# Value projection packed across batches into three full-height matmul groups, with the attention-value product contracting over all 128 partitions

A Trainium2 kernel in Tile, reviewed for correctness before it was run.

## The reference

~~~python
import numpy as np
import jax
import jax.numpy as jnp
def _softmax(x, axis=-1):
    return jax.nn.softmax(x, axis=axis)
def _gelu(x):
    return jax.nn.gelu(x, approximate=True)
def _silu(x):
    return jax.nn.silu(x)
def _sigmoid(x):
    return jax.nn.sigmoid(x)
def _layernorm(x, axis=-1, eps=1e-05):
    m = jnp.mean(x, axis=axis, keepdims=True)
    v = jnp.var(x, axis=axis, keepdims=True)
    return (x - m) / jnp.sqrt(v + eps)
def _scatter_add(tgt, idx, src, axis=0):
    return tgt.at[idx].add(src)
def _segment_sum(src, seg, n):
    return jax.ops.segment_sum(src, seg, n)
kernel_name = 'mk_xattn_seq_d1_seqx_r2_da25b8'
def setup_inputs(seed: int=0):
    np.random.seed(seed)
    _w = jnp.asarray
    def _rec_inputs():
        import jax
        import jax.numpy as jnp
        _rk = jax.random.key(seed)
        x = -0.0002928 + 1 * jax.random.normal(jax.random.fold_in(_rk, 1), (4, 2048, 512), jnp.float32)
        _lenS = 2048 - jax.random.randint(jax.random.fold_in(_rk, 7), (4,), 0, max(1, 2048 // 4) + 1, jnp.int32)
        _lenS2 = 77 - jax.random.randint(jax.random.fold_in(_rk, 8), (4,), 0, max(1, 77 // 4) + 1, jnp.int32)
        _ctx_1024P = jax.random.normal(jax.random.fold_in(_rk, 11), (4, 16, 512), jnp.float32)
        _ctx_1024c = jax.random.dirichlet(jax.random.fold_in(_rk, 511), 0.3 * jnp.ones((16,), jnp.float32), (4, 77))
        _ctx_1024t = jnp.einsum('bsk,bkd->bsd', _ctx_1024c, _ctx_1024P)
        _ctx_1024t = _ctx_1024t * jax.lax.rsqrt(jnp.mean(jnp.square(_ctx_1024t)) + 1e-12) * 0.953939
        ctx_1024 = -1.39393e-06 + 0.999914 * (_ctx_1024t + 0.3 * jax.random.normal(jax.random.fold_in(_rk, 611), (4, 77, 512), jnp.float32))
        _validS = jnp.arange(2048)[None, :] < _lenS[:, None]
        _validS2 = jnp.arange(77)[None, :] < _lenS2[:, None]
        _causal = jnp.tril(jnp.ones((2048, 2048), dtype=bool))
        mask_BxSxS2_bk1 = jnp.broadcast_to(_validS2[:, None, :], (4, 2048, 77))
        return (x, ctx_1024, mask_BxSxS2_bk1)
    x, ctx_1024, mask_BxSxS2_bk1 = _rec_inputs()
    def _L0_xattn_setup():
        import jax, jax.numpy as jnp
        import numpy as np
        B, S, D, H = (2, 1024, 512, 16)
        HD = D // H
        EPS = 1e-05
        key = jax.random.key(seed)
        ks = jax.random.split(key, 9)
        q = jax.random.normal(ks[0], (B, S, D), dtype=jnp.float32)
        k = jax.random.normal(ks[1], (B, S, D), dtype=jnp.float32)
        v = jax.random.normal(ks[2], (B, S, D), dtype=jnp.float32)
        sc = 1.0 / np.sqrt(D)
        wq = jax.random.normal(ks[3], (D, D), dtype=jnp.float32) * sc
        wk = jax.random.normal(ks[4], (D, D), dtype=jnp.float32) * sc
        wv = jax.random.normal(ks[5], (D, D), dtype=jnp.float32) * sc
        wo = jax.random.normal(ks[6], (D, D), dtype=jnp.float32) * sc
        gamma = jnp.ones((D,), dtype=jnp.float32)
        beta = jnp.zeros((D,), dtype=jnp.float32)
        causal = ~jnp.tril(jnp.ones((S, S), dtype=bool))
        mask = jnp.broadcast_to(causal, (B, S, S))
        return {'q': q, 'k': k, 'v': v, 'wq': wq, 'wk': wk, 'wv': wv, 'wo': wo, 'gamma': gamma, 'beta': beta, 'mask': mask}
    _L0_xattn_all = _L0_xattn_setup()
    _L0_xattn_in = {k: v for k, v in _L0_xattn_all.items() if k in ('wq', 'wk', 'wv', 'wo', 'gamma', 'beta')}
    del _L0_xattn_all
    return {'x': x, 'ctx_1024': ctx_1024, 'mask_BxSxS2_bk1': mask_BxSxS2_bk1, 'L0_xattn_wq': _L0_xattn_in['wq'], 'L0_xattn_wk': _L0_xattn_in['wk'], 'L0_xattn_wv': _L0_xattn_in['wv'], 'L0_xattn_wo': _L0_xattn_in['wo'], 'L0_xattn_gamma': _L0_xattn_in['gamma'], 'L0_xattn_beta': _L0_xattn_in['beta']}
def reference(x, ctx_1024, mask_BxSxS2_bk1, L0_xattn_wq, L0_xattn_wk, L0_xattn_wv, L0_xattn_wo, L0_xattn_gamma, L0_xattn_beta):
    import jax
    import jax.numpy as jnp
    def _L0_xattn_ref(q, k, v, wq, wk, wv, wo, gamma, beta, mask):
        import jax, jax.numpy as jnp
        import numpy as np
        B, S, D, H = (2, 1024, 512, 16)
        HD = D // H
        EPS = 1e-05
        Bq, Lq, _ = q.shape
        Lk = k.shape[1]
        qs = (q @ wq).reshape(Bq, Lq, H, HD).transpose(0, 2, 1, 3)
        ks_ = (k @ wk).reshape(Bq, Lk, H, HD).transpose(0, 2, 1, 3)
        vs = (v @ wv).reshape(Bq, Lk, H, HD).transpose(0, 2, 1, 3)
        scores = jnp.einsum('bhqd,bhkd->bhqk', qs, ks_) / jnp.sqrt(jnp.float32(HD))
        scores = jnp.where(mask[:, None, :, :], -jnp.inf, scores)
        attn_w = jax.nn.softmax(scores, axis=-1)
        attn = jnp.einsum('bhqk,bhkd->bhqd', attn_w, vs)
        attn = attn.transpose(0, 2, 1, 3).reshape(Bq, Lq, H * HD)
        out = attn @ wo + q
        mu = jnp.mean(out, axis=-1, keepdims=True)
        var = jnp.mean((out - mu) ** 2, axis=-1, keepdims=True)
        return (out - mu) / jnp.sqrt(var + EPS) * gamma + beta
    x = _L0_xattn_ref(x, ctx_1024, ctx_1024, L0_xattn_wq, L0_xattn_wk, L0_xattn_wv, L0_xattn_wo, L0_xattn_gamma, L0_xattn_beta, mask_BxSxS2_bk1)
    return x
_drawn_inputs = setup_inputs
def setup_inputs(seed=0):
    import zlib
    import numpy as np
    out = dict(_drawn_inputs(seed))
    spreads = {'L0_xattn_gamma': (1.0, 0.2), 'L0_xattn_beta': (0.0, 0.1)}
    factors = {}
    for name, (base, spread) in spreads.items():
        noise = np.random.default_rng([zlib.crc32(name.encode()), seed]).standard_normal(out[name].shape)
        drawn = base * np.exp(spread * noise) if base else spread * noise
        out[name] = jnp.asarray(drawn.astype(out[name].dtype))
    for name, factor in factors.items():
        out[name] = (out[name] * factor).astype(out[name].dtype)
    return out
~~~

## The kernel before

This version passed the check below.

~~~python
import contextlib
from contextlib import ExitStack
import concourse.bass as bass
import concourse.tile as tile
from concourse import mybir
from concourse._compat import with_exitstack
F32 = mybir.dt.float32
F32R = mybir.dt.float32r
BF16 = mybir.dt.bfloat16
U8 = mybir.dt.uint8
AF = mybir.ActivationFunctionType
ALU = mybir.AluOpType
AX = mybir.AxisListType
PSUM = bass.MemoryType.PSUM
P = 128
D = 512
H = 16
HD = 32
NK = 77
TAIL_K = 19
NK2 = NK + TAIL_K
NP = H // 2
PW = 160
GH = 4
NG = H // GH
HEADS = [GH * g + j for j in range(GH) for g in range(NG)]
NC_D = D // P
BLK = 256
GRP = 2 * BLK
MASKED = -3.0e38
EPS = 1.0e-5
WARM = 10
NPB = 3
KSCALE = 1.0 / HD**0.5
LATE = 48
CUT = 27
ORDER = """
S54 i31 O49 x50 T54.0 T54.3 e54.0 T54.2 T54.1 e54.3 q58 S55 +49 k47 j31 x51 Q59 t53 e54.1 T55.1 P26.4s e54.2 T55.2
P26.6s P26.9g s49 V25 P26.1s k46 T55.0 x52 u49 e55.2 P26.8s q59 T55.3 P26.5s P26.7g S56 a25.0 r54 P26.10s y49 e55.1
Q63 P26.11s T56.1 n54 T56.0 P26.3s a25.1 e55.0 b25.0 b25.1 f47 t54 e55.3 S57 O51 q63 e56.0 r55 T56.3 n55 w47 T56.2
e56.3 x53 T57.0 T57.1 S58 e57.0 f46 T57.3 O48 t55 e56.2 T57.2 P27.4s e57.1 P27.5g z49 P26.0s P27.10g +51 Q61 w46
e56.1 P26.2g T58.3 P27.6s P27.3g +48 P27.7g P27.8a r56 s48 n56 e57.3 Q62 T58.0 x54 P27.0s s51 e58.0 P27.2s u48 T58.2
w49 T58.1 e58.3 Q60 q61 y48 e57.2 x55 t56 P27.9s e58.2 P27.11s S59 q60 P27.1s r57 q62 V26 n57 e58.1 T59.3 T59.1 r58
X50 T59.0 a26.0 n58 T59.2 e59.0 t57 S60 e59.1 O50 b26.0 P28.3g P28.8s z48 P28.9g a26.1 P28.6s e59.2 T60.1 P28.0g w48
T60.3 P28.2g P28.4s T60.0 e59.3 P28.10s V27 b26.1 P28.11s s50 O52 r59 a27.1 y50 e60.1 T60.2 n59 t58 a27.0 e60.2 S61
b27.1 u50 t59 e60.3 X53 u51 T61.1 P29.10s O53 e60.0 P29.11g b27.0 P28.5s P29.2g T61.0 x56 P28.7a P29.9g +52 P28.1s
e61.1 T61.3 P29.6s x57 S62 s53 P29.7s e61.0 P29.5s O55 T61.2 P29.0s r60 y53 e61.2 P29.3s x58 x59 T62.2 n60 T62.0
P29.1s e61.3 T62.3 S63 T62.1 u53 P29.8a t60 V28 e62.3 P29.4g x60 x61 z50 X54 r61 w50 +55 e62.2 n61 T63.1 X56 T63.0
a28.1 O54 e62.0 s52 t61 u52 e63.1 b28.1 x62 x63 P30.8g P30.7s V29 a28.0 y52 P30.2g P30.10a P30.4s b28.0 P30.0g P30.6s
P30.5a y51 P30.3g O56 z53 P30.11g P30.1s e62.1 T63.2 P30.9g z52 a29.0 r62 a29.1 z51 X57 e63.0 T63.3 n62 w51 w52 s54
O57 e63.2 b29.1 h63.0 b29.0 m63.0 e63.3 t62 u54 V30 h63.1 U62.8s s56 m63.1 U62.9s s57 O59 a30.0 U62.0s u56 U62.4a t63
w53 a30.1 U62.5g U62.2s y54 U63.0a U63.11g U62.10s y56 U62.1g O58 U62.11s U63.1a s55 u57 U63.4s U62.6a U62.7s b30.1
U63.10g z54 U62.3s U63.8a U63.9g b30.0 X60 U63.6g U63.5a U63.7s y55 O61 w54 +59 u55 U63.2s +58 U63.3s z55 y57 w55 O60
s58 s59 u58 +61 u59 s61 W62 y58 W63 c62 s60 u61 X62 c63 d62 u60 d63 O62 y61 y60 z57 y59 X63 z56 z58 O63 z59 z60 s62
w60 z61 s63 u62 w61 w58 w59 y62 w57 u63 w56 y63 z62 z63 w62 w63
"""
@with_exitstack
def xattn_layernorm(
    ctx: ExitStack,
    tc: tile.TileContext,
    x: bass.AP,
    xT: bass.AP,
    xT0: bass.AP,
    ctxT: bass.AP,
    mask: bass.AP,
    wq: bass.AP,
    wk: bass.AP,
    wv: bass.AP,
    wo: bass.AP,
    gamma: bass.AP,
    beta: bass.AP,
    out: bass.AP,
):
    nc = tc.nc
    NB = mask.shape[0]
    TPB = mask.shape[2]
    NT = NB * TPB
    NBLK = NT // 2
    ctx.enter_context(tc.manual_schedule())
    const = ctx.enter_context(tc.tile_pool(name="const", bufs=1))
    sb = ctx.enter_context(tc.tile_pool(name="sb", bufs=2))
    ps = ctx.enter_context(tc.tile_pool(name="ps", bufs=8, space=PSUM))
    def bank(name):
        return ps.tile([P, 512], F32, tag="mm", name=name)
    const.tile([P, 96], F32, name="pad")
    wqh = const.tile([P, NC_D, D], F32R, name="wqh")
    wql = const.tile([P, NC_D, D], F32R, name="wql")
    woh = const.tile([P, NC_D, D], F32R, name="woh")
    wol = const.tile([P, NC_D, D], F32R, name="wol")
    kct = const.tile([P, NG, NB, NK2], F32, name="kct")
    vsb = const.tile([NK2, NB, D], F32, name="vsb")
    gam = const.tile([P, D], F32, name="gam")
    bet = const.tile([P, D], F32, name="bet")
    small = const.tile([P, 128], F32, name="small")
    ident = const.tile([P, D // 2], F32, name="ident")
    warm = ident.bitcast(BF16)
    ident = ident[:, :P]
    mhalf, mneg, gates = small[:, 0:2], small[:, 2:4], small[:, 4:5]
    pbuf = [const.tile([P, NP, PW], F32, name=f"pbuf{i}") for i in range(NPB)]
    vm = small[:NK2, 64:128].rearrange("p (a r) -> p a r", a=2)
    stage_a = sb.tile([P, 2, NC_D, D], F32, tag="PT", name="stage_a")
    stage_b = sb.tile([P, 2, NC_D, D], F32, tag="PT", name="stage_b")
    ctx_f = sb.tile([P, NC_D, NB, NK2], F32, tag="B", name="ctx_f")
    ctx_h = sb.tile([P, NC_D, NB, NK2], F32R, tag="B", name="ctx_h")
    wvh = [sb.tile([P, D], F32R, tag="o", bufs=8, name=f"wvh{c}") for c in range(NC_D)]
    wv2 = [sb.tile([P, 2, D], F32R, tag=t, name=f"wvl{t}") for t in ("AH", "AL")]
    wvl = [wv2[c // 2][:, c % 2] for c in range(NC_D)]
    ctx_2 = [sb.tile([P, 2, NB, NK2], F32R, tag=t, name=f"ctx_l{t}") for t in ("AH", "AL")]
    ctx_s = [[ctx_h[:, c], ctx_2[c // 2][:, c % 2]] for c in range(NC_D)]
    def wview(w, c):
        return w[c * P : (c + 1) * P, :]
    def split(hi, lo, src):
        nc.scalar.copy(hi, src)
        nc.vector.tensor_tensor(lo, src, hi.bitcast(F32), ALU.subtract)
    def keys_of(h):
        return slice(TAIL_K, NK2) if h % 2 == 0 else slice(0, NK)
    fx, gx, qd, qp, bat, pts = {}, {}, {}, {}, {}, {}
    scs, nmax, sums, bts, at, pas = {}, {}, {}, {}, {}, {}
    od, pos, mvs, rns, vd, ris, ends = {}, {}, {}, {}, {}, {}, []
    def load_xT(g, c):
        fx[g, c] = sb.tile([P, 2, GRP], F32, tag="xtf", name=f"xtf_{g}_{c}")
        nc.sync.dma_start(fx[g, c], xT[g, :, c : c + 2])
    def cast_xT(g, c):
        if g not in gx:
            gx[g] = [sb.tile([P, NC_D, GRP], F32R, tag=t, name=f"{t}_{g}") for t in ("xth", "xtl")]
        nc.scalar.copy(gx[g][0][:, c : c + 2], fx[g, c])
    def split_xT(g, c):
        h, l = (a[:, c : c + 2] for a in gx[g])
        nc.gpsimd.tensor_tensor(l, fx.pop((g, c)), h.bitcast(F32), ALU.subtract)
    def q_rows(pq, m, g, rs):
        h, l = gx[g]
        n = 0
        for c in range(NC_D):
            for w, r in ((wqh, h), (wqh, l), (wql, h)):
                nc.tensor.matmul(pq, w[:, c, m * P : (m + 1) * P], r[:, c, rs], start=(n == 0), stop=(n == 11))
                n += 1
    def q_visit(g, m):
        if g not in qd:
            qd[g] = sb.tile([P, NG, GRP], F32, tag="q", name=f"q_{g}")
        pq = qp[g, m] = bank(f"pq_{g}_{m}")
        if g:
            q_rows(pq, m, g, slice(0, GRP))
        else:
            for i in range(2):
                q_rows(pq[:, i * BLK : (i + 1) * BLK], m + i, 0, slice(BLK, GRP))
    def q_evac(g, m):
        pq = qp.pop((g, m))
        if g:
            nc.vector.tensor_copy(qd[g][:, m, :], pq)
        else:
            nc.vector.tensor_copy(qd[0][:, m : m + 2, BLK:], pq.rearrange("p (m r) -> p m r", m=2))
    def keys_part(pks, m, cs):
        for c in cs:
            n = 0
            for w, i in ((woh, 0), (woh, 1), (wol, 0)):
                nc.tensor.matmul(
                    pks[m][:, : NB * (NK + 1)],
                    w[:, c, m * P : (m + 1) * P],
                    ctx_s[c][i][:, :, : NK + 1],
                    start=(c == 0 and n == 0),
                    stop=(c == NC_D - 1 and n == 2),
                )
                n += 1
    def keys_evac(pks, m):
        for i, eng in ((m, nc.scalar), (m + 1, nc.vector)):
            pk = pks[i][:, : NB * (NK + 1)].rearrange("p (b k) -> p b k", b=NB)[:, :, :NK]
            for dst, src in ((kct[:, i, :, TAIL_K:], pk), (kct[:, i, :, :TAIL_K], pk[:, :, NK - TAIL_K :])):
                if eng is nc.scalar:
                    eng.activation(dst, src, AF.Copy, scale=KSCALE)
                else:
                    eng.tensor_scalar(dst, src, KSCALE, None, ALU.mult)
    def value_rows():
        vi = sb.tile([NK2, 2, 32], F32, tag="o", bufs=8, name="vi")
        for q0 in range(0, NK2, 32):
            for a, (z0, z1) in enumerate(((NK, NK2), (NK - TAIL_K, NK))):
                nc.vector.memset(vi[q0 : q0 + 32, a], 1.0)
                lo, hi = max(z0, q0), min(z1, q0 + 32)
                if lo < hi:
                    nc.vector.memset(vi[q0 : q0 + 32, a, lo - q0 : hi - q0], 0.0)
        nc.vector.transpose(vm, vi)
    def values(b):
        pv = bank(f"pv_{b}")
        n = 0
        for c in range(NC_D):
            for i, v in ((0, wvh), (0, wvl), (1, wvh)):
                nc.tensor.matmul(pv[:NK2, :], ctx_s[c][i][:, b, :], v[c], start=(n == 0), stop=(n == 11))
                n += 1
        vd[b] = pv
    def values_evac(b):
        pv = vd.pop(b)[:NK2].rearrange("p (q a d) -> p q a d", a=2, d=HD)
        for a in range(2):
            nc.vector.tensor_scalar(
                vsb[:, b].rearrange("p (q a d) -> p q a d", a=2, d=HD)[:, :, a], pv[:, :, a], vm[:, a, 0:1], None, ALU.mult
            )
    def load_wv():
        for c in range(NC_D):
            nc.sync.dma_start(stage_b[:, 0, c], wview(wv, c))
            nc.gpsimd.dma_start(wvh[c], wview(wv, c))
    def gate(src):
        nc.gpsimd.tensor_copy(gates, src)
    def split_wv():
        for c in range(NC_D):
            nc.vector.tensor_tensor(wvl[c], stage_b[:, 0, c], wvh[c].bitcast(F32), ALU.subtract)
    def load_wo():
        for c in range(NC_D):
            nc.sync.dma_start(stage_b[:, 1, c], wview(wo, c))
        nc.gpsimd.dma_start(woh, wo.rearrange("(c p) e -> p c e", p=P))
        nc.sync.dma_start(gam, gamma.to_broadcast((P, D)))
        nc.sync.dma_start(bet, beta.to_broadcast((P, D)))
    def split_wo(c):
        nc.vector.tensor_tensor(wol[:, c], stage_b[:, 1, c], woh[:, c].bitcast(F32), ALU.subtract)
    def load_mask(b):
        m8 = sb.tile([P, TPB, NK], U8, tag="m8", bufs=1, name=f"m8_{b}")
        nc.sync.dma_start(m8, mask[b])
        mb = sb.tile([P, TPB, NK2], BF16, tag="mb", name=f"mb_{b}")
        nz = sb.tile([P, TPB], F32, tag="nz", name=f"nz_{b}")
        bat[b] = (mb, nz, m8)
    def mask_bias(b, ts=slice(0, TPB)):
        mb, nz, m8 = bat[b]
        nc.vector.tensor_scalar(mb[:, ts, TAIL_K:], m8[:, ts], MASKED, None, ALU.mult)
        nc.vector.tensor_scalar(mb[:, ts, :TAIL_K], m8[:, ts, NK - TAIL_K :], MASKED, None, ALU.mult)
    def mask_nan(b):
        mb, nz, m8 = bat[b]
        nc.vector.tensor_reduce(nz, m8, AX.X, ALU.min)
        nc.vector.tensor_scalar(nz, nz, 3.0e38, 10.0, ALU.mult, ALU.mult)
        nc.vector.tensor_scalar(nz, nz, 0.0, EPS, ALU.mult, ALU.add)
    def scores(t):
        qs = qd[t // 4]
        nmax[t] = sb.tile([P, H], F32, tag="nm", bufs=3, name=f"nm_{t}")
        sums[t] = sb.tile([P, H], F32, tag="sum", bufs=3, name=f"sum_{t}")
        sc = scs[t] = [bank(f"sc_{t}_{j}") for j in range(GH)]
        for g in range(NG):
            for half in range(0, P, P // 2):
                for j in range(GH):
                    q = slice(HD * j, HD * (j + 1))
                    r0 = (t % 4) * P + half
                    nc.tensor.matmul(
                        sc[j][half : half + P // 2, g * NK : (g + 1) * NK],
                        qs[q, g, r0 : r0 + P // 2],
                        kct[q, g, t // TPB, keys_of(j)],
                        start=True,
                        stop=True,
                    )
    def maxima(t, lo, hi):
        pb = pbuf[t % NPB]
        mb = bat[t // TPB][0]
        nm = nmax[t]
        for h in HEADS[lo:hi]:
            g, j = divmod(h, GH)
            nc.vector.tensor_tensor_reduce(
                pb[:, h // 2, (h % 2) * NK : (h % 2 + 1) * NK],
                scs[t][j][:, g * NK : (g + 1) * NK],
                mb[:, t % TPB, keys_of(h)],
                -1.0,
                3.0e38,
                ALU.add,
                ALU.min,
                accum_out=nm[:, h : h + 1],
            )
    def exps(t, lo, hi):
        pb = pbuf[t % NPB]
        for h in HEADS[lo:hi]:
            nc.scalar.activation(
                pb[:, h // 2, (h % 2) * NK : (h % 2 + 1) * NK],
                pb[:, h // 2, (h % 2) * NK : (h % 2 + 1) * NK],
                AF.Exp,
                bias=nmax[t][:, h : h + 1],
                scale=-1.0,
                accum_out=sums[t][:, h : h + 1],
            )
    def recip(t):
        ris[t] = sb.tile([P, H], F32, tag="ri", bufs=3, name=f"ri_{t}")
        nc.vector.reciprocal(ris[t], sums[t])
    def normalise(t):
        pv = pbuf[t % NPB][:, :, : 2 * NK].rearrange("p q (a k) -> p q a k", a=2)
        rv = ris[t].rearrange("p (q a) -> p q a", a=2)[:, :, :, None]
        nc.gpsimd.tensor_tensor(pv, pv, rv.to_broadcast((P, NP, 2, NK)), ALU.mult)
    def half_view(ap, r):
        return ap.rearrange("p (g r a) -> p g r a", r=2, a=2)[:, :, r]
    def recip_half(t, r):
        if t not in ris:
            ris[t] = sb.tile([P, H], F32, tag="ri", bufs=3, name=f"ri_{t}")
        nc.vector.reciprocal(half_view(ris[t], r), half_view(sums[t], r))
    def normalise_half(t, r):
        pv = pbuf[t % NPB].rearrange("p (g r) w -> p g r w", r=2)[:, :, r, : 2 * NK]
        pv = pv.rearrange("p g (a k) -> p g a k", a=2)
        rv = half_view(ris[t], r)[:, :, :, None]
        nc.gpsimd.tensor_tensor(pv, pv, rv.to_broadcast((P, NG, 2, NK)), ALU.mult)
    def transp(t):
        b, tt = divmod(t, 2)
        if b not in bts:
            bts[b] = sb.tile([P, 5, 2 * NP * 32], F32, tag="B", name=f"B_{b}")
        if b < NBLK - 1:
            bt = bts[b].rearrange("p c (q t r) -> p c q t r", q=NP, t=2)[:, :, :, tt, :]
        else:
            bt = bts[b].rearrange("p c (t q r) -> p c q t r", q=NP, t=2)[:, :, :, tt, :]
        nc.vector.transpose(
            bt.rearrange("p c q r -> p q c r"),
            pbuf[t % NPB].rearrange("p q (c r) -> p q c r", c=5),
        )
    def regroup_part(b, n, queue, cols=slice(0, 2 * NP * 32)):
        if b not in pts:
            pts[b] = sb.tile([P, 4, 2, 2 * NP * 32], F32, tag="PT", name=f"PT_{b}")
        c, i = divmod(n, 4)
        bt = bts[b][32 * i : 32 * i + 32, :, cols]
        src = bt[:, 2:3].to_broadcast((32, 2, cols.stop - cols.start)) if c == 2 else bt[:, c : c + 4 : 3]
        queue.dma_start(pts[b][32 * c : 32 * c + 32, i, :, cols], src)
    def regroup(b):
        for n in range(12):
            regroup_part(b, n, nc.sync)
    def regroup_tile(t, n, queue):
        tt = t % 2
        regroup_part(t // 2, n, queue, slice(tt * NP * 32, (tt + 1) * NP * 32))
    def av(b):
        pt = pts[b].rearrange("p i a (q t r) -> p i a q t r", q=NP, t=2)
        for i in range(2):
            pas[b, i] = bank(f"pa_{b}_{i}")
        for g in range(NG):
            for j in range(GH):
                h = g * GH + j
                nc.tensor.matmul(
                    pas[b, g // 2][HD * j : HD * (j + 1), (g % 2) * BLK : (g % 2 + 1) * BLK],
                    vsb[:, 2 * b // TPB, HD * h : HD * (h + 1)],
                    pt[:NK2, :, h % 2, h // 2].rearrange("p i t r -> p t i r"),
                    start=True,
                    stop=True,
                )
    def av_tile(t):
        b, tt = divmod(t, 2)
        pt = pts[b].rearrange("p i a (t q r) -> p i a t q r", q=NP, t=2)
        pas[b, tt] = bank(f"pa_{b}_{tt}")
        for g in range(NG):
            for j in range(GH):
                h = g * GH + j
                nc.tensor.matmul(
                    pas[b, tt][HD * j : HD * (j + 1), g * P : (g + 1) * P],
                    vsb[:, t // TPB, HD * h : HD * (h + 1)],
                    pt[:NK2, :, h % 2, tt, h // 2],
                    start=True,
                    stop=True,
                )
    def at_part(b, k, i, by_tile):
        if by_tile:
            return at[b][k][:, :, i * P : (i + 1) * P], pas[b, i].rearrange("p (m r) -> p m r", m=NG)
        return at[b][k][:, 2 * i : 2 * i + 2], pas[b, i].rearrange("p (m r) -> p m r", m=2)
    def av_hi(b, i, by_tile=False):
        if b not in at:
            at[b] = [sb.tile([P, NG, BLK], F32R, tag=t, name=f"{t}_{b}") for t in ("AH", "AL")]
        nc.scalar.copy(*at_part(b, 0, i, by_tile))
    def av_lo(b, i, by_tile=False):
        hv, pv = at_part(b, 0, i, by_tile)
        nc.vector.tensor_tensor(at_part(b, 1, i, by_tile)[0], pv, hv.bitcast(F32), ALU.subtract)
    def load_x(t):
        if t < NT - 8:
            od[t] = sb.tile([P, D], F32, tag="o", bufs=8, name=f"o_{t}")
        elif t < NT - 4:
            if not ends:
                ends.append(sb.tile([P, NC_D, GRP], F32R, tag="xth", name="o_end").bitcast(F32))
            od[t] = ends[0][:, t % 4]
        else:
            if t % 2 == 0:
                ends.append(sb.tile([P, 2, GRP], F32, tag="xtf", name=f"o_end_{t}"))
            od[t] = ends[-1][:, t % 2]
        nc.sync.dma_start(od[t], x[t * P : (t + 1) * P, :])
    def resid(t):
        pos[t] = bank(f"po_{t}")
        nc.tensor.matmul(pos[t], ident, od[t], start=True, stop=False)
    def o_proj(t):
        b, tt = divmod(t, 2)
        rs = slice(tt * P, tt * P + P)
        ah, al = at[b]
        first = t not in pos
        if first:
            pos[t] = bank(f"po_{t}")
        for c in range(NC_D):
            for n, (a, w) in enumerate(((ah, woh), (ah, wol), (al, woh))):
                nc.tensor.matmul(
                    pos[t],
                    a[:, c, rs],
                    w[:, c, :],
                    start=(first and c == 0 and n == 0),
                    stop=(c == NC_D - 1 and n == 2),
                )
    def residual(t):
        nc.vector.tensor_tensor(od[t], pos.pop(t), od[t], ALU.add)
    def moments(t):
        b, tt = divmod(t, 2)
        st = sb.tile([P, 6], F32, tag="st", bufs=3, name=f"st_{t}")
        nc.vector.bn_stats(st, od[t])
        if tt == 0:
            mvs[b] = sb.tile([P, 2, 2], F32, tag="mv", bufs=3, name=f"mv_{b}")
            rns[b] = sb.tile([P, 2, 2], F32, tag="rn", bufs=3, name=f"rn_{b}")
        mv, rn = mvs[b], rns[b]
        nc.vector.bn_aggr(mv[:, tt, :], st)
        nz = bat[t // TPB][1]
        if tt == 1:
            k = (t - 1) % TPB
            nc.gpsimd.tensor_tensor(rn[:, 0, :], mv[:, :, 1], nz[:, k : k + 2], ALU.add)
            nc.gpsimd.tensor_tensor(rn[:, 0, :], rn[:, 0, :], mhalf, ALU.pow)
            nc.gpsimd.tensor_tensor(rn[:, 1, :], mv[:, :, 0], rn[:, 0, :], ALU.mult)
            nc.gpsimd.tensor_tensor(rn[:, 1, :], rn[:, 1, :], mneg, ALU.mult)
    def scale(t):
        o = od[t]
        tt = t % 2
        rn = rns[t // 2]
        nc.scalar.activation(o, o, AF.Identity, bias=rn[:, 1, tt : tt + 1], scale=rn[:, 0, tt : tt + 1])
    def affine(t):
        o = od[t]
        nc.gpsimd.tensor_tensor(o, o, gam, ALU.mult)
        nc.gpsimd.tensor_tensor(o, o, bet, ALU.add)
    def store(t):
        nc.sync.dma_start(out[t * P : (t + 1) * P, :], od.pop(t))
    def moments_one(t):
        st = sb.tile([P, 6], F32, tag="st", bufs=3, name=f"st_{t}")
        nc.vector.bn_stats(st, pos.get(t, od[t]))
        mvs[t, 1] = sb.tile([P, 4], F32, tag="mvt", bufs=64 - LATE, name=f"mvt_{t}")
        nc.vector.bn_aggr(mvs[t, 1][:, :2], st)
    def rsqrt_one(t):
        mv = mvs[t, 1]
        k = t % TPB
        nc.gpsimd.tensor_tensor(mv[:, 2:3], mv[:, 1:2], bat[t // TPB][1][:, k : k + 1], ALU.add)
        nc.gpsimd.tensor_tensor(mv[:, 2:3], mv[:, 2:3], mhalf[:, :1], ALU.pow)
    def centre(t):
        nc.vector.scalar_tensor_tensor(od[t], pos.pop(t, od[t]), mvs[t, 1][:, 0:1], gam, ALU.subtract, ALU.mult)
    def finish(t):
        nc.vector.scalar_tensor_tensor(od[t], od[t], mvs[t, 1][:, 2:3], bet, ALU.mult, ALU.add)
    nc.vector.memset(warm, 0.0)
    nc.gpsimd.memset(mhalf, -0.5)
    nc.gpsimd.memset(mneg, -1.0)
    for pb in pbuf:
        nc.gpsimd.memset(pb[:, :, 2 * NK :], 0.0)
    pw = bank("pw")
    for i in range(WARM):
        nc.tensor.matmul(pw, warm[:, :P], warm, start=True, stop=True)
    for c in range(0, NC_D, 2):
        fx[0, c] = sb.tile([P, 2, GRP], F32, tag="xtf", name=f"xtf_0_{c}")
    gx[0] = [sb.tile([P, NC_D, GRP], F32R, tag=t, name=f"{t}_0") for t in ("xth", "xtl")]
    qd[0] = sb.tile([P, NG, GRP], F32, tag="q", name="q_0")
    x0h, x0l = (a[:, :, :BLK] for a in gx[0])
    f0 = {c: fx[0, c].rearrange("p c r -> p (c r)").rearrange("p (h c r) -> p h c r", h=2, c=2) for c in (0, 2)}
    for c in range(0, NC_D, 2):
        nc.sync.dma_start(f0[c][:, 0], xT0[0, :, c : c + 2])
        nc.sync.dma_start(stage_a[:, 0, c], wview(wq, c))
        nc.sync.dma_start(stage_a[:, 0, c + 1], wview(wq, c + 1))
    for c in range(0, NC_D, 2):
        nc.sync.dma_start(ctx_f[:, c : c + 2], ctxT[:, c : c + 2])
    for c in range(NC_D):
        nc.sync.dma_start(stage_a[:, 1, c], wview(wk, c))
    load_mask(0)
    for c in range(0, NC_D, 2):
        nc.sync.dma_start(f0[c][:, 1], xT0[1, :, c : c + 2])
    value_rows()
    pq0 = [bank(f"pq_0_{m}") for m in range(NG)]
    for c in range(NC_D):
        split(x0h[:, c], x0l[:, c], f0[c // 2 * 2][:, 0, c % 2])
        split(wqh[:, c], wql[:, c], stage_a[:, 0, c])
        for m in range(NG):
            for n, (w, r) in enumerate(((wqh, x0h), (wqh, x0l), (wql, x0h))):
                nc.tensor.matmul(
                    pq0[m][:, :BLK],
                    w[:, c, m * P : (m + 1) * P],
                    r[:, c, :],
                    start=(c == 0 and n == 0),
                    stop=(c == NC_D - 1 and n == 2),
                )
    for c in range(NC_D):
        split(ctx_s[c][0], ctx_s[c][1], ctx_f[:, c])
        split(woh[:, c], wol[:, c], stage_a[:, 1, c])
    for m in range(0, NG, 2):
        nc.scalar.copy(qd[0][:, m, :BLK], pq0[m][:, :BLK])
        nc.vector.tensor_copy(qd[0][:, m + 1, :BLK], pq0[m + 1][:, :BLK])
    pks = [bank(f"pk_{m}") for m in range(NG)]
    for c in range(NC_D):
        for m in range(NG):
            keys_part(pks, m, (c,))
    for c in range(0, NC_D, 2):
        split(*(a[:, c : c + 2, BLK:] for a in gx[0]), f0[c][:, 1])
    q_visit(0, 0)
    mask_bias(0, slice(0, 1))
    gate(stage_a[:, 1, NC_D - 1, D - 1 :])
    load_wv()
    for m in range(0, NG, 2):
        keys_evac(pks, m)
    for c in range(0, NC_D, 2):
        fx[1, c] = stage_a[:, 0, c : c + 2]
        nc.sync.dma_start(fx[1, c], xT[1, :, c : c + 2])
    for c in range(0, NC_D, 2):
        load_xT(2, c)
    NGRP = NT // 4
    early = {0: [(0, 2)], 1: [(1, 0), (1, 1)], 2: [(1, 2), (1, 3)]}
    casts = {0: [(1, 0), (1, 2)], 2: [(2, 0), (2, 2)]}
    def visits(u):
        return early.get(u) or [divmod(u + 5, 4)] * (u + 5 < 4 * NGRP)
    def pieces(u):
        return casts.get(u) or [((u + 8) // 4, u % 4)] * (u + 8 < 4 * NGRP)
    evac = [(0, 0)]
    for u in range(0, 2 * CUT, 2):
        n = u // 2
        m, k = divmod(u, TPB)
        for q in pieces(u + 2):
            if u >= 4:
                load_xT(*q)
        for t in (u - 4, u - 3):
            if t >= 0:
                load_x(t)
        scores(u)
        maxima(u, 0, H // 2)
        for q in evac:
            q_evac(*q)
        maxima(u, H // 2, H)
        for q in pieces(u):
            cast_xT(*q)
        exps(u, 0, H)
        for v in list(vd):
            values_evac(v)
        for q in pieces(u):
            split_xT(*q)
        if u == 0:
            mask_bias(0, slice(1, TPB))
            split_wv()
        if u >= 6:
            o_proj(u - 6)
        for v in {2: (0,), 4: (2, 3)}.get(u, ()):
            values(v)
        for q in visits(u):
            q_visit(*q)
        if u >= 6:
            residual(u - 6)
            moments(u - 6)
        if u == 4:
            transp(2)
        if u == 2:
            load_xT(*pieces(4)[0])
        if u:
            transp(u - 1)
            regroup(n - 1)
        if u >= 8:
            scale(u - 8)
            scale(u - 7)
        if u >= 8:
            affine(u - 8)
        for q in visits(u):
            q_evac(*q)
        if u == 0:
            load_wo()
            nc.gpsimd.memset(ident, 0.0)
            nc.gpsimd.affine_select(ident, ident, [[-1, P]], ALU.not_equal, 1.0, base=0, channel_multiplier=1)
        if u == 2:
            split_wo(0)
            split_wo(1)
        if k == TPB - 6 and m + 1 < NB:
            load_mask(m + 1)
        if k == TPB - 4 and m + 1 < NB:
            mask_bias(m + 1)
        if k == TPB - 2 and m + 1 < NB:
            mask_nan(m + 1)
        recip(u)
        if u >= 4:
            av(n - 2)
            av_hi(n - 2, 0)
            av_hi(n - 2, 1)
        scores(u + 1)
        maxima(u + 1, 0, H // 4)
        if u >= 4:
            av_lo(n - 2, 0)
        maxima(u + 1, H // 4, H // 2)
        if u >= 4:
            av_lo(n - 2, 1)
        maxima(u + 1, H // 2, H)
        normalise(u)
        if u >= 8:
            affine(u - 7)
        for v in list(vd):
            values_evac(v)
        exps(u + 1, 0, H // 4)
        exps(u + 1, H // 4, H)
        if u >= 5:
            o_proj(u - 5)
        if u >= 5:
            residual(u - 5)
        if u != 2:
            transp(u)
        for v in {2: (1,)}.get(u, ()):
            values(v)
        evac = visits(u + 1)
        for q in evac:
            q_visit(*q)
        if u >= 5:
            moments(u - 5)
        if u == 0:
            mask_nan(0)
        if u == 2:
            split_wo(2)
            split_wo(3)
        recip(u + 1)
        normalise(u + 1)
        if u >= 8:
            store(u - 8)
            store(u - 7)
    tile_ops = {
        "S": scores, "r": recip, "n": normalise, "t": transp, "W": av_tile, "x": load_x, "X": resid, "O": o_proj,
        "+": residual, "u": rsqrt_one, "y": centre, "z": finish, "k": scale, "f": affine, "w": store,
    }
    tile_parts = {"T": maxima, "e": exps}
    visits = {"Q": q_visit, "q": q_evac}
    inputs = {"g": load_xT, "i": cast_xT, "j": split_xT}
    q4, by = H // 4, {"s": nc.sync, "a": nc.scalar, "g": nc.gpsimd}
    def do(op, k, part=0, queue="s"):
        if op in tile_ops:
            tile_ops[op](k)
        elif op in tile_parts:
            tile_parts[op](k, q4 * part, q4 * part + q4)
        elif op == "s":
            (moments_one if k >= LATE else moments)(k)
        elif op in "hm":
            (recip_half if op == "h" else normalise_half)(k, part)
        elif op in visits:
            visits[op](*divmod(k, 4))
        elif op in inputs:
            inputs[op](k // 2, k % 2 * 2)
        elif op == "P":
            regroup_part(k, part, by[queue])
        elif op == "U":
            regroup_tile(k, part, by[queue])
        elif op == "V":
            av(k)
        elif op in "ab":
            (av_hi if op == "a" else av_lo)(k, part)
        else:
            (av_hi if op == "c" else av_lo)(k // 2, k % 2, True)
    for word in ORDER.split():
        op, (k, part) = word[0], (word[1:] + ".").split(".")[:2]
        queue = part[-1:] if part[-1:].isalpha() else ""
        do(op, int(k), int(part[: len(part) - len(queue)] or 0), queue or "s")
def kernel(
    x,
    ctx_1024,
    mask_BxSxS2_bk1,
    L0_xattn_wq,
    L0_xattn_wk,
    L0_xattn_wv,
    L0_xattn_wo,
    L0_xattn_gamma,
    L0_xattn_beta,
):
    import numpy as np
    import concourse.bacc as bacc
    from concourse.bass_utils import run_bass_kernel_spmd
    x = np.asarray(x)
    c = np.asarray(ctx_1024)
    mk = np.asarray(mask_BxSxS2_bk1)
    B, S, Dm = x.shape
    NKc = c.shape[1]
    N = B * S
    xf = np.ascontiguousarray(x.reshape(N, Dm))
    arrays = {
        "x": xf,
        "xT": np.ascontiguousarray(xf.reshape(N // GRP, GRP, Dm // P, P).transpose(0, 3, 2, 1)),
        "xT0": np.ascontiguousarray(xf[:GRP].reshape(2, BLK, Dm // P, P).transpose(0, 3, 2, 1)),
        "ctxT": np.ascontiguousarray(
            np.concatenate([c, c[:, NK - TAIL_K :]], 1).reshape(B, NK2, Dm // P, P).transpose(3, 2, 0, 1)
        ),
        "mask": np.ascontiguousarray(mk.reshape(B, S // P, P, NKc).transpose(0, 2, 1, 3)),
        "wq": np.ascontiguousarray(L0_xattn_wq),
        "wk": np.ascontiguousarray(L0_xattn_wk),
        "wv": np.ascontiguousarray(L0_xattn_wv),
        "wo": np.ascontiguousarray(L0_xattn_wo),
        "gamma": np.ascontiguousarray(L0_xattn_gamma).reshape(1, Dm),
        "beta": np.ascontiguousarray(L0_xattn_beta).reshape(1, Dm),
    }
    nc = bacc.Bacc("TRN2", target_bir_lowering=False, num_devices=1, dynamic_dma_scratch_size=8192)
    args = [
        nc.dram_tensor(n, a.shape, mybir.dt.from_np(a.dtype), kind="ExternalInput").ap() for n, a in arrays.items()
    ]
    o = nc.dram_tensor("out", (N, Dm), F32, kind="ExternalOutput").ap()
    with tile.TileContext(nc, schedule_with_timeline_sim=True) as tc:
        xattn_layernorm(tc, *args, o)
    r = run_bass_kernel_spmd(nc, [arrays], core_ids=[0])
    return r.results[0]["out"].reshape(B, S, Dm)
~~~

## The change

The four batches' 96 context rows form 384 contiguous rows, so the value projection runs as three full 128-row matmul groups instead of four 96-row ones. Each batch's 32-row blocks then sit at rotated partitions given by `place(b, c)`, and the regrouping DMAs put the transposed probabilities at the same partitions. The fourth, unused block is made neutral: zeros in `vsb` from the row factors, and zeros in the probability buffer from a small DMA out of a constant zero tile. Both `PT` slots are blanked once per batch, so the steady state gains almost no DMA traffic.

~~~diff
--- before.py
+++ after.py
@@ -87,18 +87,18 @@
     wql = const.tile([P, NC_D, D], F32R, name="wql")
     woh = const.tile([P, NC_D, D], F32R, name="woh")
     wol = const.tile([P, NC_D, D], F32R, name="wol")
     kct = const.tile([P, NG, NB, NK2], F32, name="kct")
-    vsb = const.tile([NK2, NB, D], F32, name="vsb")
+    vsb = const.tile([P, NB, D], F32, name="vsb")
     gam = const.tile([P, D], F32, name="gam")
     bet = const.tile([P, D], F32, name="bet")
     small = const.tile([P, 128], F32, name="small")
+    zero = const.tile([P, 128], F32, name="zero")
     ident = const.tile([P, D // 2], F32, name="ident")
     warm = ident.bitcast(BF16)
     ident = ident[:, :P]
     mhalf, mneg, gates = small[:, 0:2], small[:, 2:4], small[:, 4:5]
     pbuf = [const.tile([P, NP, PW], F32, name=f"pbuf{i}") for i in range(NPB)]
-    vm = small[:NK2, 64:128].rearrange("p (a r) -> p a r", a=2)
     stage_a = sb.tile([P, 2, NC_D, D], F32, tag="PT", name="stage_a")
     stage_b = sb.tile([P, 2, NC_D, D], F32, tag="PT", name="stage_b")
     ctx_f = sb.tile([P, NC_D, NB, NK2], F32, tag="B", name="ctx_f")
     ctx_h = sb.tile([P, NC_D, NB, NK2], F32R, tag="B", name="ctx_h")
@@ -168,31 +168,36 @@
                 if eng is nc.scalar:
                     eng.activation(dst, src, AF.Copy, scale=KSCALE)
                 else:
                     eng.tensor_scalar(dst, src, KSCALE, None, ALU.mult)
+    def place(b, c):
+        return 32 * ((3 * b + c) % 4)
     def value_rows():
-        vi = sb.tile([NK2, 2, 32], F32, tag="o", bufs=8, name="vi")
-        for q0 in range(0, NK2, 32):
-            for a, (z0, z1) in enumerate(((NK, NK2), (NK - TAIL_K, NK))):
-                nc.vector.memset(vi[q0 : q0 + 32, a], 1.0)
-                lo, hi = max(z0, q0), min(z1, q0 + 32)
-                if lo < hi:
-                    nc.vector.memset(vi[q0 : q0 + 32, a, lo - q0 : hi - q0], 0.0)
-        nc.vector.transpose(vm, vi)
-    def values(b):
-        pv = bank(f"pv_{b}")
+        vi = sb.tile([P, NB, 2, 32], F32, tag="o", bufs=8, name="vi")
+        vt = sb.tile([P, NB, 2, 32], F32, tag="o", bufs=8, name="vt")
+        nc.gpsimd.memset(vi, 1.0)
+        for b in range(NB):
+            nc.gpsimd.memset(vi[place(b, 1) : place(b, 1) + 32, b, 1, NK - TAIL_K - 32 :], 0.0)
+            nc.gpsimd.memset(vi[place(b, 2) : place(b, 2) + 32, b, 0, NK - 64 :], 0.0)
+            nc.gpsimd.memset(vi[place(b, 2) : place(b, 2) + 32, b, 1, : NK - 64], 0.0)
+            nc.gpsimd.memset(vi[place(b, 3) : place(b, 3) + 32, b], 0.0)
+        nc.vector.transpose(vt.rearrange("p b a r -> p (b a r)"), vi.rearrange("p b a r -> p (b a r)"))
+        vd["rows"] = vt
+    def values(i):
+        pv = bank(f"pv_{i}")
         n = 0
         for c in range(NC_D):
-            for i, v in ((0, wvh), (0, wvl), (1, wvh)):
-                nc.tensor.matmul(pv[:NK2, :], ctx_s[c][i][:, b, :], v[c], start=(n == 0), stop=(n == 11))
+            for k, v in ((0, wvh), (0, wvl), (1, wvh)):
+                keys = ctx_s[c][k].rearrange("p b k -> p (b k)")[:, i * P : (i + 1) * P]
+                nc.tensor.matmul(pv, keys, v[c], start=(n == 0), stop=(n == 11))
                 n += 1
-        vd[b] = pv
-    def values_evac(b):
-        pv = vd.pop(b)[:NK2].rearrange("p (q a d) -> p q a d", a=2, d=HD)
-        for a in range(2):
-            nc.vector.tensor_scalar(
-                vsb[:, b].rearrange("p (q a d) -> p q a d", a=2, d=HD)[:, :, a], pv[:, :, a], vm[:, a, 0:1], None, ALU.mult
-            )
+        vd[i] = pv
+    def values_evac(i):
+        pv = vd.pop(i).rearrange("p (q a d) -> p q a d", a=2, d=HD)
+        for b, p0, p1 in {0: ((0, 0, P), (1, 96, P)), 1: ((1, 0, 96), (2, 64, P)), 2: ((2, 0, 64), (3, 0, P))}[i]:
+            vb = vsb[p0:p1, b].rearrange("p (q a d) -> p q a d", a=2, d=HD)
+            for a in range(2):
+                nc.vector.tensor_scalar(vb[:, :, a], pv[p0:p1, :, a], vd["rows"][p0:p1, b, a, 0:1], None, ALU.mult)
     def load_wv():
         for c in range(NC_D):
             nc.sync.dma_start(stage_b[:, 0, c], wview(wv, c))
             nc.gpsimd.dma_start(wvh[c], wview(wv, c))
@@ -300,12 +305,17 @@
         )
     def regroup_part(b, n, queue, cols=slice(0, 2 * NP * 32)):
         if b not in pts:
             pts[b] = sb.tile([P, 4, 2, 2 * NP * 32], F32, tag="PT", name=f"PT_{b}")
+            if 2 * b % TPB in (0, 2):
+                r0 = place(2 * b // TPB, 3)
+                blank = pts[b][r0 : r0 + 32].rearrange("p i a (n w) -> p (i a n) w", w=P)
+                nc.sync.dma_start(blank, zero[r0 : r0 + 32, None, :].to_broadcast(blank.shape))
         c, i = divmod(n, 4)
         bt = bts[b][32 * i : 32 * i + 32, :, cols]
         src = bt[:, 2:3].to_broadcast((32, 2, cols.stop - cols.start)) if c == 2 else bt[:, c : c + 4 : 3]
-        queue.dma_start(pts[b][32 * c : 32 * c + 32, i, :, cols], src)
+        r0 = place(2 * b // TPB, c)
+        queue.dma_start(pts[b][r0 : r0 + 32, i, :, cols], src)
     def regroup(b):
         for n in range(12):
             regroup_part(b, n, nc.sync)
     def regroup_tile(t, n, queue):
@@ -320,9 +330,9 @@
                 h = g * GH + j
                 nc.tensor.matmul(
                     pas[b, g // 2][HD * j : HD * (j + 1), (g % 2) * BLK : (g % 2 + 1) * BLK],
                     vsb[:, 2 * b // TPB, HD * h : HD * (h + 1)],
-                    pt[:NK2, :, h % 2, h // 2].rearrange("p i t r -> p t i r"),
+                    pt[:, :, h % 2, h // 2].rearrange("p i t r -> p t i r"),
                     start=True,
                     stop=True,
                 )
     def av_tile(t):
@@ -334,9 +344,9 @@
                 h = g * GH + j
                 nc.tensor.matmul(
                     pas[b, tt][HD * j : HD * (j + 1), g * P : (g + 1) * P],
                     vsb[:, t // TPB, HD * h : HD * (h + 1)],
-                    pt[:NK2, :, h % 2, tt, h // 2],
+                    pt[:, :, h % 2, tt, h // 2],
                     start=True,
                     stop=True,
                 )
     def at_part(b, k, i, by_tile):
@@ -426,8 +436,9 @@
         nc.vector.scalar_tensor_tensor(od[t], od[t], mvs[t, 1][:, 2:3], bet, ALU.mult, ALU.add)
     nc.vector.memset(warm, 0.0)
     nc.gpsimd.memset(mhalf, -0.5)
     nc.gpsimd.memset(mneg, -1.0)
+    nc.gpsimd.memset(zero, 0.0)
     for pb in pbuf:
         nc.gpsimd.memset(pb[:, :, 2 * NK :], 0.0)
     pw = bank("pw")
     for i in range(WARM):
@@ -510,18 +521,18 @@
         maxima(u, H // 2, H)
         for q in pieces(u):
             cast_xT(*q)
         exps(u, 0, H)
-        for v in list(vd):
+        for v in [v for v in vd if v != "rows"]:
             values_evac(v)
         for q in pieces(u):
             split_xT(*q)
         if u == 0:
             mask_bias(0, slice(1, TPB))
             split_wv()
         if u >= 6:
             o_proj(u - 6)
-        for v in {2: (0,), 4: (2, 3)}.get(u, ()):
+        for v in {2: (0,), 4: (2,)}.get(u, ()):
             values(v)
         for q in visits(u):
             q_visit(*q)
         if u >= 6:
@@ -569,9 +580,9 @@
         maxima(u + 1, H // 2, H)
         normalise(u)
         if u >= 8:
             affine(u - 7)
-        for v in list(vd):
+        for v in [v for v in vd if v != "rows"]:
             values_evac(v)
         exps(u + 1, 0, H // 4)
         exps(u + 1, H // 4, H)
         if u >= 5:
~~~

## The check

The check is the build for the chip, then a run in the instruction-level simulator with its race detector on. The run must end, and the outputs must be finite and agree with the reference within bounds. The ways it can end:

A. it passes
B. a data race: two accesses to the same memory (SBUF, PSUM or DRAM) that nothing orders, a PSUM bank conflict among them
C. a semaphore race: a wait that different increments can meet, or an increment or clear that is not ordered with a wait and can change what the wait sees
D. deadlock or hang: instructions wait on each other for ever, whether the build finds the cycle, the simulator stops, or the run times out
E. NaN or inf turns up in an output or on the way
F. wrong values: finite, but they differ from the reference by more than the check allows
G. a read of memory that was never written or still holds another tile's data, or an access out of bounds
H. the build refuses the kernel: no space, an operand or instruction that the hardware rules do not allow, or a check of the builder such as low-precision accumulation
I. the chip stops the program with an error

## The review, before the run

**Placement.** The unused block `place(b, 3)` is at partition 96, 64, 32, 0 for batches 0 to 3. The `values_evac` ranges give batch 0 rows 0–127 from chunk 0. Batch 1 gets 96–127 from chunk 0 and 0–95 from chunk 1. Batch 2 gets 64–127 from chunk 1 and 0–63 from chunk 2, and batch 3 gets 0–127 from chunk 2. Every partition of `vsb` is written, and the unused block is a finite product times 0. Safe.

**Row factors.** Even heads must drop rows 77–95, which is block 2 from column 13. Odd heads must drop 58–76, which is block 1 from column 26 and block 2 up to column 13. The memsets use `NK - TAIL_K - 32` = 26 and `NK - 64` = 13. The Vector transpose works on independent 32×32 blocks (the Trainium skill, "VectorE: DVE Perf Modes"), so flattening to [128, 256] keeps block positions. Safe.

**Order of values.** Chunk 0 is evacuated in the second half of u=2, chunk 1 in u=4 after `exps(u, 0, H)`, and chunk 2 in the second half of u=4. `av(0)` in u=4 needs only batch 0, and `av(8)` is much later. Each chunk fills one PSUM bank with one 12-matmul group, and there is one bank allocation fewer than before. Safe.

**Tag `o`.** The first writes are `vi`, `vt`, four `wvh`, `o_0`, `o_1`: eight slots. `o_2` comes at u=6, when `vi`, `vt` and `wvh` have had their last use. No slot cycle.

**SBUF space.** `zero` adds 512 B per partition. Summing every tag with each slot rounded to 32 B gives about 221,248 B. The active 224 KiB (the Trainium skill, "SBUF — State Buffer") less the 8,192 B scratch is 221,184 B. Without rounding the sum is about 220,856 B, which fits. This is a real doubt that depends on how slots are rounded and whether the unwritten `pad` is charged.

**Probability buffer: the least trusted place.** `regroup_part` creates a new tile per block pair with `pts[b] = sb.tile(... tag="PT" ...)`. It blanks the unused block only under `if 2 * b % TPB in (0, 2)`. With TPB = 16 that is b = 0, 1, 8, 9, 16, 17, 24, 25. The twelve regroup DMAs write three 32-row blocks, 96 partitions.

`av` now reads `pt[:, :, h % 2, h // 2]`, all 128 partitions, where it used to read `pt[:NK2, ...]`.

Take b = 2. `regroup(2)` runs at u=6, and 2·2 % 16 = 4, so no blank is issued. The tile takes the slot that `pts[0]` released. Rows 0–95 are written by `pts[2]`'s own DMAs, while rows 96–127 hold the zeros that `pts[0]`'s blank left there. At u=8, `av(2)` reads those rows as part of its moving operand.

The bytes are numerically right: the two slots alternate, nothing else in the batch writes that block, and `vsb` is zero there. But they belong to an earlier tile. No write through `pts[2]` covers them, and the simulator refuses such a read. The same holds for b = 3–7, 10–15, 18–23 and 26–31, including `av_tile`. Persistence like this could use a `const` buffer, as `pbuf` has for its padding columns, or a blank for every tile.

`pts[0]` and `pts[1]` are fully written, so the first two products go through.

**Races.** The blank DMA and the regroup DMAs write disjoint partitions. `av(0)` waits for the blank, and the Tensor queue is in order, so `av(2)` is ordered after it in time. The fault is ownership of the bytes, not a race.

**Numerics and operands.** The partition ranges start at 0, 32, 64 or 96 and stay within 128. The blank view is [32, 32, 128] against a broadcast source of the same shape. The F32R split products are unchanged.

Chances: A 0.09, B 0.02, C 0.01, D 0.02, E 0.03, F 0.03, G 0.64, H 0.15, I 0.01.

Forecast: G

## The result

The version was refused by the build.

~~~text
ValueError: Not enough space for pool "sb" with 148.6875 kb per partition, max_allocated=0 in MemoryType.SB. There was 148.46875 kb per partition left
  Pool allocated at kernel.py:81
  line 688, in kernel: xattn_layernorm(tc, *args, o)
~~~

## The repair

A later version passed the same check. Against the failing version:

~~~diff
--- before.py
+++ after.py
@@ -92,14 +92,14 @@
     gam = const.tile([P, D], F32, name="gam")
     bet = const.tile([P, D], F32, name="bet")
     small = const.tile([P, 128], F32, name="small")
-    zero = const.tile([P, 128], F32, name="zero")
     ident = const.tile([P, D // 2], F32, name="ident")
-    warm = ident.bitcast(BF16)
+    warm, zero = ident.bitcast(BF16), ident[:, P:]
     ident = ident[:, :P]
     mhalf, mneg, gates = small[:, 0:2], small[:, 2:4], small[:, 4:5]
     pbuf = [const.tile([P, NP, PW], F32, name=f"pbuf{i}") for i in range(NPB)]
     stage_a = sb.tile([P, 2, NC_D, D], F32, tag="PT", name="stage_a")
     stage_b = sb.tile([P, 2, NC_D, D], F32, tag="PT", name="stage_b")
+    stages = (stage_a, stage_b)
     ctx_f = sb.tile([P, NC_D, NB, NK2], F32, tag="B", name="ctx_f")
     ctx_h = sb.tile([P, NC_D, NB, NK2], F32R, tag="B", name="ctx_h")
     wvh = [sb.tile([P, D], F32R, tag="o", bufs=8, name=f"wvh{c}") for c in range(NC_D)]
@@ -305,7 +305,7 @@
         )
     def regroup_part(b, n, queue, cols=slice(0, 2 * NP * 32)):
         if b not in pts:
-            pts[b] = sb.tile([P, 4, 2, 2 * NP * 32], F32, tag="PT", name=f"PT_{b}")
+            pts[b] = stages[b % 2].rearrange("p i a n -> p (i a n)").rearrange("p (i a n) -> p i a n", i=4, a=2)
             if 2 * b % TPB in (0, 2):
                 r0 = place(2 * b // TPB, 3)
                 blank = pts[b][r0 : r0 + 32].rearrange("p i a (n w) -> p (i a n) w", w=P)
@@ -437,7 +437,6 @@
     nc.vector.memset(warm, 0.0)
     nc.gpsimd.memset(mhalf, -0.5)
     nc.gpsimd.memset(mneg, -1.0)
-    nc.gpsimd.memset(zero, 0.0)
     for pb in pbuf:
         nc.gpsimd.memset(pb[:, :, 2 * NK :], 0.0)
     pw = bank("pw")
~~~

## Which parts matter

Each of these was run through the same check:

- only the part of the repair at lines 95 to 97 (from `zero = const.tile([P, 128], F32, name="zero")`) of the failing version: read memory that it had not written, or went out of bounds ("RuntimeError: Attempt to read data for sbuf tensor PT_2_1182 (id: 88) accessed memory that's potentially conflicting with /   - PT_0_695 (line 307, id: 58)")
- only the part of the repair at lines 103 to 103 (from `ctx_f = sb.tile([P, NC_D, NB, NK2], F32, tag="B", name="ctx_f")`) of the failing version: was refused by the build, as before
- only the part of the repair at lines 440 to 440 (from `nc.gpsimd.memset(zero, 0.0)`) of the failing version: was refused by the build, as before
- the repair without its part at lines 95 to 97 (from `zero = const.tile([P, 128], F32, name="zero")`) of the failing version: was refused by the build, as before
- the repair without its part at lines 308 to 308 (from `pts[b] = sb.tile([P, 4, 2, 2 * NP * 32], F32, tag="PT", name=f"PT_{b}"`) of the failing version: read memory that it had not written, or went out of bounds ("RuntimeError: Attempt to read data for sbuf tensor PT_2_1181 (id: 88) accessed memory that's potentially conflicting with /   - PT_0_694 (line 308, id: 58)")
- the repair without its part at lines 440 to 440 (from `nc.gpsimd.memset(zero, 0.0)`) of the failing version: passed the check

## Why

**The fault.** `zero = const.tile([P, 128], F32, name="zero")` adds 128 × 4 = 512 B per partition to the `const` pool, and SBUF had no room for it. The other `const` change, `vsb` from `[NK2, NB, D]` to `[P, NB, D]`, costs nothing per partition: a tile with fewer partitions reserves its bytes on all of them. `vi` and `vt` are 1,024 B each and live in the 2,048 B slots of tag `o`, so the `sb` pool does not grow either.

**The arithmetic.** The message gives 148.6875 KiB (152,256 B) needed for `sb` and 148.46875 KiB (152,032 B) left, a shortage of 224 B. Without `zero`, 152,544 B would be left, which is 288 B to spare. That is why the earlier version built: 288 B were free and the change asked for 512 B.

The need can be counted from the code, with each slot padded to 32 B:

- `PT`: 32,768
- `B`: 20,480
- `o`: 16,384
- `AH` and `AL`: 16,384
- `xtf`: 8,192
- `xth` and `xtl`: 32,768
- `q`: 16,384
- `m8`: 1,248
- `mb`: 6,144
- `nz`: 128
- `nm`, `sum`, `ri`: 576
- `st`, `mv`, `rn`: 288
- `mvt`: 512

The sum is 152,256 B, exactly the message's figure. Without padding it would be 151,864 B, which would have fitted in 152,032 B. The padding of the small statistics tiles and `m8` (392 B) is therefore part of the total that decides.

**What removes it.** The hunk at lines 95 to 97 drops the tile and takes `ident[:, P:]` as `zero`. The `ident` tile is 256 fp32 wide for the warm-up view, and only its first 128 columns become the identity. `nc.vector.memset(warm, 0.0)` already clears the whole tile, and the later `memset` and `affine_select` touch only the first half. So the upper half stays zero and costs nothing. This is a real cure: the 512 B are no longer asked for. With this hunk alone the build goes through; without it the rest of the repair is refused as before.

**A second fault behind it.** With lines 95 to 97 alone, the run stops on a read of `PT_2` that conflicts with `PT_0`. `regroup_part` makes a new `PT` tile for each `b`, but it blanks the unused 32 partitions only for the first two `b` of a batch, while `av` now reads all 128 partitions. Line 308 replaces the fresh tile by a view of `stages[b % 2]`, so both buffers keep one owner and the zeros stay theirs. Leaving out line 308 gives the same conflict. Line 103 only defines `stages`; alone it is refused as before. The repair without line 103 was not run, but line 308 uses that name.

**What has no part in it.** Removing `nc.gpsimd.memset(zero, 0.0)` at line 440 is tidying. Alone it is refused as before, and the repair without it passes.

**Not settled.** The `const` tiles sum to 68,992 B. If the never-written `pad` (384 B) is charged with them, the budget with 152,032 B left is 221,024 B, which is 160 B less than 224 KiB minus the 8,192 B scratch. Nothing shown says what holds those 160 B.

## On a chip

No program is produced, so this fault does no harm on a chip; this rests on the build's message. The limit itself is physical apart from the scratch and a small remainder: the Trainium skill's "SBUF — State Buffer" gives 224 KiB active per partition on trn2, and the scratch size is set in the kernel's code.

## The review in hindsight

The review had the deciding number and did not follow it. It wrote "Summing every tag with each slot rounded to 32 B gives about 221,248 B" against a budget of 221,184 B, already 64 B over. It then set against this "Without rounding the sum is about 220,856 B, which fits", and left open the rounding and whether `pad` is charged.

Padding to 32 B is a fixed rule of the tile allocator, so the unrounded sum was no real alternative. The same count for the passing version gives 220,736 B, 448 B under the review's budget, and `zero` adds 512 B. H got 0.15 where the count, with `pad` charged, pointed to a refusal, and a build refusal comes before any simulated read.

The step on `PT` was correct. The run with only lines 95 to 97 repaired stops on `PT_2` against `PT_0`, the very pair it worked out for b = 2. That fault is real but second in order.

## What to carry to other kernels

When a change adds a tile to a pool that lives for the whole kernel, sum bytes per partition over all SBUF pools open at once with every slot padded to 32 B, and compare the growth with the slack of the last version that built. Here 512 B met 288 B of slack. If the padded sum is over the budget, forecast the refusal even when a later fault is certain, because the build comes first. A small constant can sometimes be taken from an already cleared part of an existing tile; check that the tile is held throughout and that nothing later writes that part. And data meant to outlast a rotating tile needs one tile that is held throughout, as the second fault here shows.
